# A change to a kernel

A Trainium2 kernel in raw Bass. Each change is traced through the code before it is run; then its result is given, and at the end why.

## The inputs

From the reference program:

~~~python
kernel_name = 'mk_cond_seq_d2_seqx_r4_1e7ce3'
~~~

The reference program's inputs, by name, type and shape:

~~~text
x: float32 [8, 256, 256]
cond_1024: float32 [8, 256]
mask_BxSxSx11_ik0: int32 [8, 256, 256, 11]
L0_cond_W_self: float32 [256, 512]
L0_cond_b_self: float32 [256]
L0_cond_w_bias: float32 [11]
L0_cond_b_bias: float32 []
L0_cond_Wq: float32 [2, 256, 256]
L0_cond_bq: float32 [2, 256]
L0_cond_Wk: float32 [2, 256, 256]
L0_cond_bk: float32 [2, 256]
L0_cond_Wout: float32 [2, 16, 16, 256]
L0_cond_bout: float32 [2, 256]
L1_cond_Wm: float32 [256, 1536]
L1_cond_bm: float32 [1536]
L1_cond_Lam_re: float32 [64]
L1_cond_Lam_im: float32 [64]
L1_cond_B_re: float32 [64, 256]
L1_cond_B_im: float32 [64, 256]
L1_cond_C_re: float32 [256, 64]
L1_cond_C_im: float32 [256, 64]
L1_cond_D_diag: float32 [256]
L1_cond_log_step: float32 [64]
L1_cond_Wc: float32 [256, 512]
L1_cond_bc: float32 [512]
L1_cond_W1: float32 [256, 1024]
L1_cond_b1: float32 [1024]
L1_cond_W2: float32 [1024, 256]
L1_cond_b2: float32 [256]
~~~

## The kernel

This version passes the check below. Parts that the changes do not touch are left out, as marked.

~~~python
from contextlib import ExitStack
import numpy as np
import concourse.bass as bass
from concourse import mybir
F32 = mybir.dt.float32
F32R = mybir.dt.float32r
I32 = mybir.dt.int32
ALU = mybir.AluOpType
ACT = mybir.ActivationFunctionType
AX_X = mybir.AxisListType.X
P = 128
B = 8
N = 256
F = 256
KT = F // P
# ... lines 16 to 19 left out
M = 20
L = 11
HM = H * M
HB = P // G
CH = 6
CR = CH * M
# ... lines 26 to 28 left out
KV = B * M
GB = 4
GR = GB * M
S = 64
FF = 4 * F
FT = FF // P
# ... lines 35 to 48 left out
C_KVSEL = C_BSEL + B
C_TIME = C_KVSEL + KV
C_SIGN = C_TIME + N
C_ROW = C_SIGN + 1
C_ONE = C_ROW + P
C_BIASROW = C_ONE + GR
# ... lines 55 to 58 left out
C_END = C_GSEL + GB * CR
def constants():
# ... lines 61 to 67 left out
    for n, (lo, hi) in enumerate(CHUNK_COLS):
        for r in range(CR):
# ... lines 70 to 75 left out
    for b in range(B):
# ... lines 77 to 79 left out
    gsel = c[:, C_GSEL:C_GSEL + GB * CR].reshape(P, GB, CH, M)
    for b in range(GB):
# ... lines 82 to 87 left out
    c[:, C_ONE:C_ONE + GR] = 1
    c[64, C_BIASROW] = c[96, C_BIASROW] = 1
    return c
def build(nc, dram):
    ctx = ExitStack()
    with ctx:
        def sb(name, shape, dt=F32):
            return ctx.enter_context(nc.sbuf_tensor(name, shape, dt))
        def sem(name):
            return ctx.enter_context(nc.semaphore(name))
# ... lines 98 to 103 left out
        gsel_r = sb("gsel_r", [P, GB, CR], F32R)
# ... lines 105 to 110 left out
        w2 = stage[:, 2:4].rearrange("p a (b n) -> p (a b) n", n=F)
        wself_h, wself_l = sb("wself_h", [P, KT, F], F32R), sb("wself_l", [P, KT, F], F32R)
        wq_h, wq_l = sb("wq_h", [P, KT, D * F], F32R), sb("wq_l", [P, KT, D * F], F32R)
        gl_h, gl_l = sb("gl_h", [P, FT, N], F32R), sb("gl_l", [P, FT, N], F32R)
        wk_h, wk_l, wout_h, wout_l = (g[:, k * FT // 2:(k + 1) * FT // 2].rearrange("p (k a) n -> p k (a n)", k=KT)
                                      for g in (gl_h, gl_l) for k in range(2))
        w1_h, w1_l = sb("w1_h", [P, KT, FF], F32R), sb("w1_l", [P, KT, FF], F32R)
        w2_h, w2_l = sb("w2_h", [P, FT, F], F32R), sb("w2_l", [P, FT, F], F32R)
        NMOD = 8 * KT
        late = sb("late", [P, KT * NMOD * P])
        wmod = late[:, :].rearrange("p (k n) -> p k n", k=KT)
        gl = late[:, 0:FT * N].rearrange("p (k n) -> p k n", n=N)
        aT, cz, ffT, y2 = (late[:, (FT + 2 * k) * N:(FT + 2 * k + 2) * N].rearrange("p (k n) -> p k n", n=N)
                           for k in range(4))
        condT = sb("condT", [P, KT, P])
        rows = sb("rows", [1, F + D * F])
        small = sb("small", [P, 2 * D * KT + NMOD + FT + 2 * KT])
        bq, bk, bmod, b12 = (small[:, a:b] for a, b in (
            (0, D * KT), (D * KT, 2 * D * KT), (2 * D * KT, 2 * D * KT + NMOD),
            (2 * D * KT + NMOD, 2 * D * KT + NMOD + FT + 2 * KT)))
        lbias = sb("lbias", [P, L + 1])
        wbias, bbias = lbias[:, 0:L], lbias[:, L:L + 1]
        xkv = sb("xkv", [P, KT, KV])
        xkv_h, xkv_l = sb("xkv_h", [P, KT, KV], F32R), sb("xkv_l", [P, KT, KV], F32R)
        nzkv = sb("nzkv", [P, KV], F32R)
# ... lines 136 to 143 stand in the diff
        sci = sb("sci", [P, 1], I32)
        bri = sb("bri", [P, 2, F])
        bw = sb("bw", [P, 2, F])
        bt = sb("bt", [P, 3, F])
        bwT = sb("bwT", [P, KT, 2, P])
        cri = sb("cri", [P, 2, F])
        cw = sb("cw", [P, 2, F])
        rot = sb("rot", [P, 2, N])
        mod = sb("mod", [P, NMOD, B])
        par_a = sb("par_a", [P, B, 8])
        par_f = sb("par_f", [P, B, 8])
        pt = sb("pt", [P, 4, KT, B])
# ... lines 156 to 197 left out
        sign = const[:, C_SIGN:C_SIGN + 1]
        fh, fl = v(6), v(7)
        kr, ki, kis, krs = v(23), v(24), v(26), v(27)
        tb = [v[:, k] for v in (res, y2_kept, uT) for k in range(2)]
        ps = ctx.enter_context(nc.psum_tensor("ps", [P, 8, 512], F32))
        ROWS, FEAT, SCORE, PROB, B6, B7 = 0, 1, 2, 4, 6, 7
        VO = PROB, B7
        def bank(n, *dims):
            size = int(np.prod(dims))
            return ps[:, n, 0:size] if len(dims) == 1 else ps[:, n, 0:size].rearrange(
                "p (a b) -> p a b", a=dims[0])
        s_const, s_wselfq, s_rows, s_small, s_lam, s_bri, s_cri, s_wmod = (sem(n) for n in (
# ... lines 210 to 212 left out
        split_order = ("wself", "xkv", "wk", "wq", "wout", "w1", "w2")
        loaded = {n: sem(n + "_loaded") for n in split_order}
        high = sem("high_parts")
        low, low_mlp = sem("low_parts"), sem("low_parts_mlp")
        at = {n: k + 1 for k, n in enumerate(split_order)}
        parts = {"wself": (wself, wself_h, wself_l), "xkv": (xkv, xkv_h, xkv_l), "wk": (wk, wk_h, wk_l),
                 "wq": (wq, wq_h, wq_l), "wout": (wout, wout_h, wout_l), "w1": (w1, w1_h, w1_l),
                 "w2": (w2, w2_h, w2_l)}
        cleared, consts_r, cond_ready, qw_ready, kv_sums, nzkv_ready = (sem(n) for n in (
            "cleared", "consts_rounded", "cond_part_ready", "qw_ready", "kv_sums", "nzkv_ready"))
        skv_ready, skv_hs, skv_ls, kh_ready, kh_copied = (sem(n) for n in (
            "skv_ready", "skv_h_ready", "skv_l_ready", "kh_ready", "kh_copied"))
        vo_ready, vo_hs, vo_ls, vo_spread, vo_copied = (sem(n) for n in (
            "vo_ready", "vo_h_ready", "vo_l_ready", "vo_spread", "vo_copied"))
        mod_ready, mod_copied, params_step = sem("mod_ready"), sem("mod_copied"), sem("params_ready")
        s5_step, turns, rot_ready, bw_ready, cw_ready, bwt_ready, bwt_copied = (sem(n) for n in (
            "s5_step", "turns_ready", "rot_ready", "bw_ready", "cw_ready", "bwt_ready", "bwt_copied"))
        tables_step, weights_step = sem("tables_step"), sem("weights_step")
        turn_parts, b_scales = sem("turn_parts_ready"), sem("b_scales_ready")
# ... lines 232 to 258 left out
        def waited(eng, signal, value):
            if not (isinstance(value, int) and value <= 0):
                eng.wait_ge(signal, value)
        def stepper(eng, chain):
            count = {}
            def step(ins, signal=chain):
                count[signal.name] = count.get(signal.name, 0) + 1
                ins.then_inc(signal, 1)
                eng.wait_ge(signal, count[signal.name])
            return step
        def all_turns(eng, turn):
            turn(2, 1, 0, None)
            with eng.Fori(0, B - 3) as i:
                turn(i + 3, i + 2, i + 1, i)
            turn(None, B - 1, B - 2, B - 3)
            turn(None, None, B - 1, B - 2)
            turn(None, None, None, B - 1)
        @block.sync
        def _(sp):
            def load_xT(u):
                waited(sp, x_low, u)
                sp.dma_start(xT[:], dram["xT"][bass.ds(u, 1)].rearrange("b p k n -> (b p) k n")).then_inc(s_xT, 16)
            def load_adj(u):
                waited(sp, counted, u)
                waited(sp, label_floats, u)
                sp.dma_start(adj[:], dram["adj"][bass.ds(u, 1)].rearrange("b p t l -> (b p) t l")).then_inc(s_adj, 16)
            def load_x(u):
                waited(sp, y_ready, u)
# ... lines 287 to 302 left out
            sp.dma_start(wmod[:], dram["wmod"]).then_inc(s_wmod, 16)
            load_x(0)
            for name, before in (("w1", "wq"), ("w2", "wout")):
                sp.wait_ge(low, at[before])
                if name == "w2":
# ... lines 308 to 315 left out
            with sp.Fori(0, B - 4) as i:
# ... lines 317 to 320 left out
            load_x(B - 1)
            for u in range(B - 4, B):
                store(u)
            sp.wait_ge(s_out, 16 * (GIVEN + B))
        @block.gpsimd
        def _(pool):
            step = stepper(pool, s5_step)
            def exp_steps(out, v, t):
                n, r, q, w = (sc[:, t + k:t + k + 1] for k in range(4))
                step(pool.tensor_scalar(q, v, -87.0, 88.0, ALU.max, ALU.min))
                step(pool.tensor_scalar(n, q, LOG2E, ROUND, ALU.mult, ALU.add))
# ... lines 332 to 336 left out
                step(pool.tensor_scalar(q, r, 1.0 / 5040, 1.0 / 720, ALU.mult, ALU.add))
                for c in (1.0 / 120, 1.0 / 24, 1.0 / 6, 0.5, 1.0, 1.0):
                    step(pool.tensor_scalar(q, q, r, c, ALU.mult, ALU.add))
                step(pool.tensor_scalar(sci[:], n, 127.0, 8388608.0, ALU.add, ALU.mult))
# ... lines 341 to 347 left out
                                   ALU.mult).then_inc(label_weighed, 1)
            def key_blocks(u):
                waited(pool, scored, NT * u)
                keys = kh[:, :, bass.ds(u * M, M)]
                pool.tensor_tensor(kbd[:], keys.unsqueeze(2).broadcast_to([P, D * KT, HB, M]),
                                   const[:, C_KMASK:C_KMASK + HB].unsqueeze(1).unsqueeze(3)
# ... lines 354 to 359 stand in the diff
                                   ALU.mult).then_inc(vbd_ready, 1)
            def probabilities(u, t):
                pool.wait_ge(inverted, NT * u + t + 1)
                pool.tensor_tensor(soft[:, t], soft[:, t], srec[:, t].unsqueeze(2).broadcast_to([P, D * H, M]),
                                   ALU.mult).then_inc(probs_ready, 1)
            def rstd_of(u, k):
                pool.wait_ge(mv_s[k], NT * u + NT)
                pool.tensor_tensor(veps[:, k], mv[:, k, :, 1], eps[:], ALU.add).then_inc(veps_s[k], 1)
# ... lines 368 to 371 left out
            def take_s5_params(u):
                waited(pool, a_ready, KT * u)
                pool.tensor_copy(cur_a[:], par_a[:, bass.ds(u, 1), :].rearrange("p b k -> p (b k)")).then_inc(cur_a_s, 1)
            def take_mlp_params(u):
                waited(pool, m_ready, KT * u)
# ... lines 377 to 384 left out
            def mlp_low_part(name):
                whole, part_h, part_l = parts[name]
                pool.wait_ge(high, at[name])
                pool.tensor_tensor(part_l[:], whole[:], f32(part_h[:]), ALU.subtract).then_inc(low_mlp, 1)
            def turn(un, ua, ub, uc):
# ... lines 390 to 401 left out
                if uc is None:
                    mlp_low_part("w2")
                if ua is not None:
                    probabilities(ua, 0)
                    probabilities(ua, 1)
# ... lines 407 to 423 left out
            step(pool.tensor_scalar(n, th, 1.0 / TWO_PI, ROUND, ALU.mult, ALU.add))
# ... lines 425 to 428 left out
            step(pool.tensor_scalar(r, th, 1.0 / TWO_PI, None, ALU.mult))
            step(pool.tensor_scalar(fh, r, 4096.0, ROUND, ALU.mult, ALU.add))
            step(pool.tensor_scalar(fh, fh, ROUND, 1.0 / 4096, ALU.subtract, ALU.mult))
            step(pool.tensor_tensor(fl, r, fh, ALU.subtract), turn_parts)
            pool.wait_ge(kh_copied, D * KT)
            pool.wait_ge(s_const, 16)
# ... lines 435 to 445 stand in the diff
            step(pool.tensor_tensor(nr, a, cs, ALU.mult))
            step(pool.tensor_scalar(nr, nr, 1.0, None, ALU.subtract))
            step(pool.tensor_tensor(ni, a, sn, ALU.mult))
            step(pool.tensor_tensor(den, lr, lr, ALU.mult))
            step(pool.tensor_tensor(e, li, li, ALU.mult))
            step(pool.tensor_tensor(den, den, e, ALU.add))
            step(pool.tensor_tensor(kr, nr, lr, ALU.mult))
            step(pool.tensor_tensor(e, ni, li, ALU.mult))
            step(pool.tensor_tensor(kr, kr, e, ALU.add))
            step(pool.tensor_tensor(ki, ni, lr, ALU.mult))
            step(pool.tensor_tensor(e, nr, li, ALU.mult))
            step(pool.tensor_tensor(ki, ki, e, ALU.subtract))
            step(pool.memset(c2, -1.0))
            step(pool.tensor_tensor(den, den, c2, ALU.pow))
            step(pool.tensor_tensor(kr, kr, den, ALU.mult))
            step(pool.tensor_tensor(ki, ki, den, ALU.mult))
            step(pool.tensor_tensor(kis, ki, sign, ALU.mult))
            step(pool.tensor_tensor(krs, kr, sign, ALU.mult))
            step(pool.tensor_scalar(krs, krs, -1.0, None, ALU.mult), b_scales)
# ... lines 465 to 471 stand in the diff
        def _(act):
            def tokens_high(u):
                act.wait_ge(s_xT, 16 * u + 16)
                waited(act, feat_ready, u)
                act.activation(x_h[:], xT[:], ACT.Copy).then_inc(x_high, 1)
            def label_float(u):
                act.wait_ge(s_adj, 16 * u + 16)
                waited(act, label_sums, u)
                act.activation(weighed[:], adj[:], ACT.Copy).then_inc(label_floats, 1)
            def features_high(u):
                act.wait_ge(feat_ready, u + 1)
                act.activation(sf_h[:], bank(FEAT, KT, N), ACT.Copy).then_inc(feat_h, 1)
            def queries(u, d):
                act.wait_ge(q_ready, D * u + d + 1)
                for k in range(KT):
                    act.activation(qT[:, d, k], bank(ROWS + d, KT, N)[:, k], ACT.Identity,
                                   bias=bq[:, d * KT + k:d * KT + k + 1]).then_inc(q_copied, 1)
            def additive(u):
                act.wait_ge(addt_ready, u + 1)
                act.activation(addT[:], bank(PROB + 1, NT, P), ACT.Copy).then_inc(addt_copied, 1)
# ... lines 492 to 494 left out
            def transposed(u, t):
                act.wait_ge(pt_ready, NT * u + t + 1)
                act.activation(pT[0:CR, t], ps[0:CR, PROB:PROB + D, 0:NC * P], ACT.Copy).then_inc(pt_copied, 1)
            def s5_input(u):
                act.wait_ge(lnt_ready[0], u + 1)
                act.wait_ge(cur_a_s, u + 1)
                for k in range(KT):
                    act.activation(uT[:, k], bank(B6, KT, N)[:, k], ACT.Identity, bias=cur_a[:, 2 + k:3 + k],
                                   scale=cur_a[:, k:k + 1]).then_inc(u_ready, 1)
            def mlp_input(u):
                act.wait_ge(lnt_ready[1], u + 1)
                act.wait_ge(cur_f_s, u + 1)
                waited(act, m_ls, u)
                for k in range(KT):
                    act.activation(mt[:, k], bank(B6, KT, N)[:, k], ACT.Identity, bias=cur_f[:, 2 + k:3 + k],
                                   scale=cur_f[:, k:k + 1]).then_inc(m_ready, 1)
            def gelus(u, q):
                if q == 0:
                    act.wait_ge(ff_ready, KT * (GIVEN + u))
                act.wait_ge(h_ready, FT // 2 * u + q + 1)
                for k in (2 * q, 2 * q + 1):
                    act.activation(gl[:, k], bank((PROB, B7)[q % 2], 2, N)[:, k % 2], ACT.Gelu_apprx_tanh,
                                   bias=b12[:, k:k + 1]).then_inc(gelu_s, 1)
                act.wait_ge(gelu_s, FT * u + 2 * q + 2)
                act.activation(gl_h[:, 2 * q:2 * q + 2], gl[:, 2 * q:2 * q + 2], ACT.Copy).then_inc(gl_hs, 1)
            def mlp_output(u):
                act.wait_ge(cur_g_s, u + 1)
                for k in range(KT):
# ... lines 523 to 540 stand in the diff
                    keep_y2(uc)
                if ua is not None:
# ... lines 543 to 559 stand in the diff
                if uc is not None:
                    mlp_output(uc)
            def high_part(name):
# ... lines 563 to 571 stand in the diff
            act.dma_start(small[:], dram["small"]).then_inc(s_small, 16)
            act.dma_start(lbias[:], dram["lbias"].broadcast_to([P, L + 1])).then_inc(s_small, 16)
            high_part("wself")
            high_part("xkv")
            tokens_high(0)
            high_part("wk")
            act.dma_start(bri[:], dram["b_ri"]).then_inc(s_bri, 16)
            act.dma_start(cri[:], dram["c_ri"]).then_inc(s_cri, 16)
            act.wait_ge(skv_ready, 1)
            act.activation(skv_h[:], bank(SCORE, KT, KV), ACT.Copy).then_inc(skv_hs, 1)
# ... lines 582 to 584 left out
            for d in range(D):
                act.wait_ge(kh_ready, d + 1)
                for k in range(KT):
                    act.activation(kh[:, d * KT + k], bank(SCORE + 1 + d, KT, KV)[:, k], ACT.Identity,
# ... lines 589 to 597 left out
            exponentials(0, 0)
            exponentials(0, 1)
            for g in range(B // GB):
                act.wait_ge(vo_ready, g + 1)
                act.activation(vo_h[0:GR, g], ps[0:GR, VO[g], :], ACT.Copy).then_inc(vo_hs, 1)
            copy_values(0)
# ... lines 604 to 618 stand in the diff
            def three(out, wh, wl, xh, xl, first, last):
                pe.matmul(out, wh, xh, start=first, stop=False, skip_group_check=True)
                pe.matmul(out, wh, xl, start=False, stop=False, skip_group_check=True)
                return pe.matmul(out, wl, xh, start=False, stop=last, skip_group_check=True)
            def rowsums(u):
                pe.wait_ge(x_high, u + 1)
                pe.wait_ge(x_low, u + 1)
                waited(pe, q_copied, D * KT * u)
                for k in range(KT):
                    for part in (x_h, x_l):
                        last = pe.matmul(bank(ROWS, N), ones_r[:], part[:, k], start=k == 0 and part is x_h,
                                         stop=k == KT - 1 and part is x_l)
                last.then_inc(row_sums, 1)
            def features(u):
                waited(pe, y_ready, u)
                for f in range(KT):
                    for k in range(KT):
                        cols = slice(f * P, (f + 1) * P)
                        three(bank(FEAT, KT, N)[:, f], wself_h[:, k, cols], wself_l[:, k, cols], x_h[:, k], x_l[:, k],
                              f == 0 and k == 0, False)
                pe.wait_ge(nz_ready, u + 1)
                for f in range(KT):
                    last = pe.matmul(bank(FEAT, KT, N)[:, f], qw[:, f * P:(f + 1) * P], nz[:], start=False,
                                     stop=f == KT - 1, skip_group_check=True)
                last.then_inc(feat_ready, 1)
            def queries(u, d):
# ... lines 645 to 647 left out
                for f in range(KT):
                    cols = slice(d * F + f * P, d * F + (f + 1) * P)
                    for k in range(KT):
                        last = three(bank(ROWS + d, KT, N)[:, f], wq_h[:, k, cols], wq_l[:, k, cols],
                                     sf_h[:, k], sf_l[:, k], k == 0, k == KT - 1)
                last.then_inc(q_ready, 1)
            def additive(u):
                pe.wait_ge(add_ready, 2 * u + 2)
                waited(pe, pt_copied, NT * u)
                for t in range(NT):
                    last = pe.transpose(bank(PROB + 1, NT, P)[:, t], addn[:, t].rearrange("p d m -> p (d m)"), ident)
                last.then_inc(addt_ready, 1)
            def scores(u, t):
# ... lines 661 to 665 left out
                for d in range(D):
                    out = ps[:, (SCORE, ROWS)[t] + d, 0:HM]
                    pe.matmul(out, addT[:, t], rep_r[:, d], start=True, stop=False, skip_group_check=True)
                    for k in range(KT):
                        last = pe.matmul(out[:, k * HB * M:(k + 1) * HB * M], qT[:, d, k, rows_t],
                                         kbd[:, d * KT + k].rearrange("p h m -> p (h m)"), start=False,
                                         stop=k == KT - 1, skip_group_check=True)
                last.then_inc(scored, 1)
            def prob_transposes(u, t):
                pe.wait_ge(probs_ready, NT * u + t + 1)
                waited(pe, pt_copied, NT * u + t)
                if t == 0:
                    waited(pe, gelu_s, FT * (u - 1) - 2)
                for d in range(D):
                    rows_of = soft[:, t, d * H:(d + 1) * H].rearrange("p h m -> p (h m)")
                    for c, h in enumerate(CHUNK_HEAD):
                        last = pe.transpose(ps[0:CR, PROB + d, c * P:(c + 1) * P],
                                            rows_of[:, h * M:h * M + CR], ident)
                last.then_inc(pt_ready, 1)
            def own_features(u):
                pe.wait_ge(shifted_s, NT * u + NT)
                for t in range(NT):
                    rows_t = slice(t * P, (t + 1) * P)
                    for k in range(KT):
                        out = ps[:, FEAT, t * F + k * P:t * F + (k + 1) * P]
                        pe.matmul(out, sf_h[:, k, rows_t], ident_r[:], start=t == 0 and k == 0, stop=False,
                                  skip_group_check=True)
                        pe.matmul(out, sf_l[:, k, rows_t], ident_r[:], start=False, stop=False,
                                  skip_group_check=True)
            def attend(u, t):
                if t == 0:
                    pe.wait_ge(vbd_ready, u + 1)
                pe.wait_ge(pt_copied, NT * u + t + 1)
                for d in range(D):
                    for c, (lo, hi) in enumerate(CHUNK_COLS):
                        last = pe.matmul(ps[:, FEAT, t * F + lo:t * F + hi], pT[0:CR, t, d, c * P:(c + 1) * P],
                                         vbd[0:CR, d, lo:hi], start=False,
                                         stop=t == NT - 1 and d == D - 1 and c == NC - 1, skip_group_check=True)
                if t == NT - 1:
                    last.then_inc(attended, 1)
            def ln_transposes(u, n):
                pe.wait_ge(ln_s[n], NT * u + NT)
                if n == 0:
                    waited(pe, m_ready, KT * u)
                for t in range(NT):
                    for k in range(KT):
                        last = pe.transpose(bank(B6, KT, N)[:, k, t * P:(t + 1) * P],
                                            ln[:, n, t, k * P:(k + 1) * P], ident)
                last.then_inc(lnt_ready[n], 1)
            def s5_in(u):
                pe.wait_ge(u_ready, KT * u + KT)
                for s in range(2):
                    for k in range(KT):
                        last = pe.matmul(bank(B6, 2, N)[:, s], bwT[:, k, s], uT[:, k], start=k == 0,
                                         stop=k == KT - 1)
                last.then_inc(bu_ready, 1)
            def s5_out(u):
                pe.wait_ge(cz_s, u + 1)
                for f in range(KT):
                    for s in range(2):
                        last = pe.matmul(bank(B6, KT, N)[:, f], cw[:, s, f * P:(f + 1) * P], cz[:, s],
                                         start=s == 0, stop=s == 1)
                last.then_inc(c_ready, 1)
            def s5_transposes(u):
                pe.wait_ge(a_ready, KT * (u + 1))
                for t in range(NT):
                    for k in range(KT):
                        last = pe.transpose(bank(B6, NT, F)[:, t, k * P:(k + 1) * P],
                                            aT[:, k, t * P:(t + 1) * P], ident)
                last.then_inc(at_ready, 1)
            def mlp_up(u, q):
# ... lines 737 to 741 left out
                if q >= 2:
                    pe.wait_ge(gelu_s, FT * u + 2 * q - 2)
                for j in range(2):
                    cols = slice((2 * q + j) * P, (2 * q + j + 1) * P)
                    for k in range(KT):
                        last = three(bank((PROB, B7)[q % 2], 2, N)[:, j], w1_h[:, k, cols],
                                     w1_l[:, k, cols], m_h[:, k], m_l[:, k], k == 0, k == KT - 1)
                last.then_inc(h_ready, 1)
            def mlp_down(u, q, ua):
                if q == 0 and ua is not None:
                    pe.wait_ge(shifted_s, NT * ua + 1)
                pe.wait_ge(gl_hs, FT // 2 * u + q + 1)
                pe.wait_ge(gl_ls, FT // 2 * u + q + 1)
                for f in range(KT):
                    cols = slice(f * P, (f + 1) * P)
                    for k in (2 * q, 2 * q + 1):
                        last = three(ps[:, SCORE + f, 0:N], w2_h[:, k, cols], w2_l[:, k, cols], gl_h[:, k],
                                     gl_l[:, k], k == 0, k == FT - 1)
                    if q == FT // 2 - 1:
                        last.then_inc(ff_ready, 1)
            def mlp_transposes(u):
                for k in range(KT):
                    pe.wait_ge(ff_copied, KT * (GIVEN + u) + k + 1)
                    for t in range(NT):
# ... lines 766 to 780 stand in the diff
                if ua is not None:
# ... lines 782 to 805 stand in the diff
                    attend(ua, 0)
                if ub is not None:
# ... lines 808 to 819 stand in the diff
            for k in range(KT):
                pe.matmul(bank(B6, F), condT[:, k], wselfq[:, k], start=k == 0, stop=False)
            pe.wait_ge(s_rows, 16)
            pe.wait_ge(s_const, 16)
            pe.matmul(bank(B6, F), const[0:1, C_ROW:C_ROW + P], rows[:, 0:F], start=False, stop=True)\
                .then_inc(cond_ready, 1)
            pe.wait_ge(high, at["xkv"])
            pe.wait_ge(low, at["xkv"])
            for k in range(KT):
                for part in (xkv_h, xkv_l):
                    last = pe.matmul(bank(B7, KV), ones_r[:], part[:, k], start=k == 0 and part is xkv_h,
                                     stop=k == KT - 1 and part is xkv_l)
            last.then_inc(kv_sums, 1)
            rowsums(0)
            for f in range(KT):
                out, cols = bank(SCORE, KT, KV)[:, f], slice(f * P, (f + 1) * P)
                for k in range(KT):
                    three(out, wself_h[:, k, cols], wself_l[:, k, cols], xkv_h[:, k], xkv_l[:, k], k == 0, False)
                if f == 0:
                    pe.wait_ge(qw_ready, 3)
                    pe.wait_ge(nzkv_ready, 4)
                last = pe.matmul(out, qw[:, cols], nzkv[:], start=False, stop=True, skip_group_check=True)
            last.then_inc(skv_ready, 1)
            features(0)
            pe.wait_ge(high, at["wk"])
            pe.wait_ge(low, at["wk"])
            pe.wait_ge(skv_hs, 1)
            pe.wait_ge(skv_ls, 1)
            for d in range(D):
                for f in range(KT):
                    cols = slice(d * F + f * P, d * F + (f + 1) * P)
                    for k in range(KT):
                        last = three(bank(SCORE + 1 + d, KT, KV)[:, f], wk_h[:, k, cols], wk_l[:, k, cols],
                                     skv_h[:, k], skv_l[:, k], k == 0, k == KT - 1)
                last.then_inc(kh_ready, 1)
            pe.wait_ge(high, at["wq"])
# ... lines 856 to 881 stand in the diff
            scores(0, 1)
            pe.wait_ge(high, at["wout"])
            pe.wait_ge(low, at["wout"])
            pe.wait_ge(kh_copied, D * KT)
            for g in range(B // GB):
                out, keys = ps[0:GR, VO[g], :], slice(g * GR, (g + 1) * GR)
                for k in range(KT):
# ... lines 889 to 919 stand in the diff
            def nonzero(u):
                dve.wait_ge(row_sums, u + 1)
                dve.tensor_scalar(nz[0:64], ps[0:64, ROWS, 0:N], 0.0, const[0:64, bass.ds(u + C_BSEL, 1)],
                                  ALU.not_equal, ALU.mult).then_inc(nz_ready, 1)
            def features_low(u):
                dve.wait_ge(feat_h, u + 1)
                dve.tensor_tensor(sf_l[:], bank(FEAT, KT, N), f32(sf_h[:]), ALU.subtract).then_inc(feat_l, 1)
            def label_counts(u):
                dve.wait_ge(s_adj, 16 * u + 16)
                dve.tensor_reduce(count[:], adj[:], AX_X, ALU.add).then_inc(counted, 1)
            def label_biases(u):
# ... lines 931 to 933 left out
                dve.tensor_reduce(vbias[:], weighed[:], AX_X, ALU.add).then_inc(label_sums, 1)
                dve.wait_ge(label_sums, u + 1)
                dve.wait_ge(label_add, 2 * u + 1)
                dve.scalar_tensor_tensor(out=addv[:].rearrange("p t d m -> p (t d m)"), in0=vbias[:],
                                         scalar=bbias[:], in1=masked[:], op0=ALU.add, op1=ALU.add)\
                    .then_inc(label_add, 1)
                dve.wait_ge(label_add, 2 * u + 2)
                waited(dve, addt_ready, u)
# ... lines 942 to 945 left out
            def shift(u, t):
                dve.wait_ge(scored, NT * u + t + 1)
                first = (SCORE, ROWS)[t]
                s = ps[:, first:first + D, 0:HM].rearrange("p d (h m) -> p d h m", m=M)
# ... lines 950 to 954 left out
            def sums(u, t):
                dve.wait_ge(exped, NT * u + t + 1)
                dve.tensor_reduce(ssum[:, t], soft[:, t], AX_X, ALU.add).then_inc(summed, 1)
                dve.wait_ge(summed, NT * u + t + 1)
                dve.reciprocal(srec[:, t], ssum[:, t]).then_inc(inverted, 1)
            def residual(u):
                dve.wait_ge(attended, u + 1)
                dve.wait_ge(s_x, 16 * u + 16)
                dve.scalar_tensor_tensor(out=y[:], in0=bank(FEAT, NT, F), scalar=0.0, in1=x[:], op0=ALU.max,
                                         op1=ALU.add).then_inc(y_ready, 1)
            def statistics(u, n):
                v = (y, y2)[n]
                dve.wait_ge((y_ready, y2_ready)[n], u + 1)
                for t in range(NT):
                    dve.bn_stats(st[:, n, t], v[:, t]).then_inc(stats_s[n], 1)
            def aggregate(u, n, op):
                dve.wait_ge(stats_s[n], NT * u + NT)
                op()
                for t in range(NT):
                    dve.bn_aggr(mv[:, n, t], st[:, n, t]).then_inc(mv_s[n], 1)
# ... lines 975 to 980 left out
            def scan(u):
                dve.wait_ge(bu_ready, u + 1)
                dve.tensor_tensor(bu[:], bank(B6, 2, N), rot[:], ALU.mult).then_inc(bu_turned, 1)
                dve.wait_ge(bu_turned, u + 1)
                dve.tensor_tensor(zin[:], bu[:, 0], bu[:, 1], ALU.add).then_inc(zin_s, 1)
                dve.wait_ge(zin_s, u + 1)
                dve.tensor_tensor_scan(z[:], sc[:, 1:2].broadcast_to([P, N]), zin[:], 0.0, ALU.mult, ALU.add)\
# ... lines 988 to 991 left out
            def gated(u):
                dve.wait_ge(c_ready, u + 1)
                dve.wait_ge(gdu_ready, u + 1)
                for k in range(KT):
                    dve.scalar_tensor_tensor(out=aT[:, k], in0=bank(B6, KT, N)[:, k], scalar=cur_a[:, 4 + k:5 + k],
                                             in1=gdu[:, k], op0=ALU.mult, op1=ALU.add).then_inc(a_ready, 1)
            def s5_residual(u):
                dve.wait_ge(at_ready, u + 1)
                waited(dve, y2_copied, u)
                dve.tensor_tensor(y2[:], bank(B6, NT, F), y[:], ALU.add).then_inc(y2_ready, 1)
            def mlp_high(u):
                dve.wait_ge(m_ready, KT * u + KT)
                waited(dve, h_ready, FT // 2 * u)
# ... lines 1005 to 1008 left out
            def gelu_low(u, q):
                dve.wait_ge(gl_hs, FT // 2 * u + q + 1)
                two = slice(2 * q, 2 * q + 2)
                dve.tensor_tensor(gl_l[:, two], gl[:, two], f32(gl_h[:, two]), ALU.subtract).then_inc(gl_ls, 1)
            def result(u):
                dve.wait_ge(fft_ready, u + 1)
                dve.wait_ge(s_out, 16 * (GIVEN + u))
                dve.tensor_tensor(res[:], bank(B7, NT, F), y2_kept[:], ALU.add).then_inc(res_ready, 1)
            def turn(un, ua, ub, uc):
# ... lines 1018 to 1041 left out
                if ub is not None:
                    s5_residual(ub)
                    statistics(ub, 1)
                    aggregate(ub, 1, lambda: None if ua is None else sums(ua, 1))
# ... lines 1046 to 1050 left out
                if ua is not None:
                    residual(ua)
                    statistics(ua, 0)
                if ub is not None:
                    if ua is None:
                        mlp_low(ub)
                    else:
                        aggregate(ua, 0, lambda: mlp_low(ub))
                if uc is not None:
                    result(uc)
            def low_part(name):
                whole, part_h, part_l = parts[name]
                dve.wait_ge(high, at[name])
# ... lines 1064 to 1069 left out
            dve.tensor_copy(qw[:], bank(B6, F)).then_inc(qw_ready, 1)
            dve.wait_ge(qw_ready, 1)
            for r in (32, 96):
                dve.tensor_tensor(qw[r:r + 32], ps[r:r + 32, B6, 0:F], f32(qw[r:r + 32]), ALU.subtract)\
                    .then_inc(qw_ready, 1)
# ... lines 1075 to 1081 left out
            dve.scalar_tensor_tensor(out=nzkv[0:64], in0=ps[0:64, B7, 0:KV], scalar=0.0,
# ... lines 1083 to 1087 left out
            dve.tensor_tensor(skv_l[:], bank(SCORE, KT, KV), f32(skv_h[:]), ALU.subtract).then_inc(skv_ls, 1)
            low_part("wq")
            features_low(0)
            dve.tensor_copy(ident_r[:], ident).then_inc(consts_r, 1)
            label_counts(0)
            step = stepper(dve, tables_step)
# ... lines 1094 to 1097 left out
            step(dve.tensor_scalar(T(1), T(0), ROUND, ROUND, ALU.add, ALU.subtract))
            step(dve.tensor_tensor(T(0), T(0), T(1), ALU.subtract))
            step(dve.tensor_scalar(T(2), time, fl, None, ALU.mult))
            step(dve.tensor_tensor(T(0), T(0), T(2), ALU.add))
            step(dve.tensor_scalar(T(3), T(0), 0.25, None, ALU.add))
            step(dve.tensor_scalar(T(1), T(0), ROUND, ROUND, ALU.add, ALU.subtract))
            step(dve.tensor_scalar(T(2), T(3), ROUND, ROUND, ALU.add, ALU.subtract))
# ... lines 1105 to 1107 left out
            dve.tensor_copy(rep_r[:].rearrange("p d k -> p (d k)"), const[:, C_REP:C_REP + D * HM]).then_inc(consts_r, 1)
# ... lines 1109 to 1111 left out
            dve.tensor_copy(gsel_r[:].rearrange("p b k -> p (b k)"), const[:, C_GSEL:C_GSEL + GB * CR])\
                .then_inc(consts_r, 1)
            shift(0, 0)
            shift(0, 1)
            for g in range(B // GB):
                sums(0, g)
                dve.wait_ge(vo_hs, g + 1)
# ... lines 1119 to 1124 stand in the diff
                              ALU.add).then_inc(mod_copied, 1)
            dve.wait_ge(mod_copied, 1)
            shift_a, scale_a, gate_a, shift_f, scale_f, gate_f, scale_c, shift_c = (
                mod[:, KT * j:KT * j + KT] for j in range(8))
            pa = [par_a[:, :, KT * j:KT * j + KT].rearrange("p b k -> p k b") for j in range(4)]
            pf = [par_f[:, :, KT * j:KT * j + KT].rearrange("p b k -> p k b") for j in range(4)]
            per_feature = lambda j: b12[:, j:j + KT].unsqueeze(2).broadcast_to([P, KT, B])
            step(dve.tensor_scalar(pa[0], scale_a, 1.0, None, ALU.add))
            step(dve.tensor_copy(pa[1], shift_a))
            step(dve.tensor_copy(pa[2], gate_a))
            step(dve.tensor_tensor(pa[3], gate_a, per_feature(FT + KT), ALU.mult))
            step(dve.tensor_scalar(pt[:, 0], scale_f, 1.0, None, ALU.add))
            step(dve.tensor_scalar(pt[:, 1], scale_c, 1.0, None, ALU.add))
            step(dve.tensor_tensor(pf[0], pt[:, 0], pt[:, 1], ALU.mult))
            step(dve.tensor_tensor(pt[:, 2], shift_c, pt[:, 0], ALU.mult))
# ... lines 1140 to 1160 stand in the diff
           L1_cond_Lam_re, L1_cond_Lam_im, L1_cond_B_re, L1_cond_B_im, L1_cond_C_re, L1_cond_C_im,
           L1_cond_D_diag, L1_cond_log_step, L1_cond_Wc, L1_cond_bc, L1_cond_W1, L1_cond_b1, L1_cond_W2,
           L1_cond_b2):
    import concourse.bacc as bacc
    from concourse.bass_utils import run_bass_kernel_spmd
    def on_rows(a):
# ... lines 1167 to 1174 left out
    pairs = pairs.reshape(B, NT, P, D * M, L).transpose(0, 2, 1, 3, 4).reshape(B, P, NT * D * M, L)
    cond = np.zeros((P, KT, P), np.float32)
    cond[:, :, 0:B] = cond[:, :, 32:32 + B] = on_rows(np.asarray(cond_1024).T)
# ... lines 1178 to 1180 left out
    arrays = {
        "const": constants(),
        "x": x,
        "xT": np.ascontiguousarray(x.reshape(B, N, KT, P).transpose(0, 3, 2, 1)),
# ... lines 1185 to 1188 left out
        "condT": cond,
# ... lines 1190 to 1194 left out
        "wmod": on_rows(np.concatenate([np.asarray(L1_cond_Wm), np.asarray(L1_cond_Wc)], axis=1)),
# ... lines 1196 to 1199 left out
        "w2": on_rows(L1_cond_W2),
# ... lines 1201 to 1206 left out
    dram["out"] = nc.dram_tensor("out", (B, N, F), F32, kind="ExternalOutput").ap()
    build(nc, dram)
    return run_bass_kernel_spmd(nc, [arrays], core_ids=[0]).results[0]["out"]
~~~

## The check

Each version is built for the chip and then run in the instruction-level simulator with its race detector on. The run must end, and the outputs must be finite and agree with the reference within bounds. A version can fail by a data race, a semaphore race, a deadlock, NaN or inf, wrong values, a read of memory that it has not written, or a refusal by the build. The simulator fills memory that was never written with NaN and refuses most reads of bytes that still belong to an earlier tile.

## Change 1, to the kernel above

~~~diff
--- before.py
+++ after.py
@@ -136,8 +136,7 @@
         qw = sb("qw", [P, F], F32R)
         skv_h, skv_l = sb("skv_h", [P, KT, KV], F32R), sb("skv_l", [P, KT, KV], F32R)
         kh = sb("kh", [P, D * KT, KV])
-        vo_h, vo_l = (w2_l[:, k * FT // 2:(k + 1) * FT // 2].rearrange("p (g a) n -> p g (a n)", g=B // GB)
-                      for k in range(2))
+        vo_h, vo_l = (g[:, 0:FT // 2].rearrange("p (g a) n -> p g (a n)", g=B // GB) for g in (gl_h, gl_l))
         vo_all = sb("vo_all", [P, B, D * F])
         lam = sb("lam", [P, 3])
         sc = sb("sc", [P, 40])
@@ -354,6 +353,7 @@
                                    .broadcast_to([P, D * KT, HB, M]), ALU.mult).then_inc(kbd_ready, 1)
             def value_blocks(u):
                 waited(pool, attended, u)
+                pool.wait_ge(vo_copied, u + 1)
                 pool.tensor_tensor(vbd[0:CR, :, :], vo_all[0:CR, bass.ds(u, 1), :]
                                    .rearrange("p b (d f) -> p (b d) f", d=D),
                                    const[0:CR, C_VMASK:C_VMASK + F].unsqueeze(1).broadcast_to([CR, D, F]),
@@ -435,11 +435,10 @@
             key_blocks(0)
             pool.wait_ge(s_small, 16 * 2)
             label_weights(0)
-            pool.wait_ge(vo_copied, 1)
+            probabilities(0, 0)
+            probabilities(0, 1)
             pool.wait_ge(s_const_late, 16)
             value_blocks(0)
-            probabilities(0, 0)
-            probabilities(0, 1)
             pool.wait_ge(rot_ready, 2)
             cs, sn = rot[:, 0, 1:2], rot[:, 1, 1:2]
             nr, ni, den, e, c2 = v(20), v(21), v(22), v(25), v(28)
@@ -465,7 +464,6 @@
             mlp_low_part("w1")
             rstd_of(0, 0)
             x_parts(1)
-            pool.wait_ge(vo_copied, B)
             pool.wait_ge(params_step, 11)
             all_turns(pool, turn)
         @block.scalar
@@ -523,18 +521,24 @@
                     act.wait_ge(ff_ready, KT * (GIVEN + u) + k + 1)
                     act.activation(ffT[:, k], ps[:, SCORE + k, 0:N], ACT.Identity, bias=cur_g[:, 2 + k:3 + k],
                                    scale=cur_g[:, k:k + 1]).then_inc(ff_copied, 1)
+            def copy_values(b):
+                act.wait_ge(vo_spread, b + 1)
+                act.activation(vo_all[0:CR, b], ps[0:CR, B7, :], ACT.Copy).then_inc(vo_copied, 1)
             def keep_y2(u):
                 act.wait_ge(y2_ready, u + 1)
                 act.wait_ge(res_ready, GIVEN + u)
                 act.activation(y2_kept[:], y2[:], ACT.Copy).then_inc(y2_copied, 1)
             def turn(un, ua, ub, uc):
-                if uc is not None:
+                if uc is None:
+                    copy_values(2)
+                else:
                     gelus(uc, 0)
                 if ua is not None:
                     features_high(ua)
                 if ub is not None:
                     s5_input(ub)
                 if uc is None:
+                    copy_values(3)
                     high_part("w2")
                 else:
                     gelus(uc, 1)
@@ -543,17 +547,25 @@
                     queries(ua, 0)
                     queries(ua, 1)
                     additive(ua)
-                if uc is not None:
+                if uc is None:
+                    copy_values(4)
+                    copy_values(5)
+                else:
                     gelus(uc, 2)
                     gelus(uc, 3)
                 if ua is not None:
                     exponentials(ua, 0)
+                if uc is None:
+                    copy_values(6)
                 if un is not None:
                     label_float(un)
                     tokens_high(un)
                 if ua is not None:
                     exponentials(ua, 1)
                     transposed(ua, 0)
+                if uc is None:
+                    copy_values(7)
+                if ua is not None:
                     transposed(ua, 1)
                 if ub is not None:
                     mlp_input(ub)
@@ -563,9 +575,6 @@
                 whole, part_h, _ = parts[name]
                 act.wait_ge(loaded[name], 16)
                 act.activation(part_h[:], whole[:], ACT.Copy).then_inc(high, 1)
-            def copy_values(b):
-                act.wait_ge(vo_spread, b + 1)
-                act.activation(vo_all[0:CR, b], ps[0:CR, (B7, B6)[b % 2], :], ACT.Copy).then_inc(vo_copied, 1)
             act.dma_start(wselfq[:], dram["wselfq"]).then_inc(s_wselfq, 16)
             act.dma_start(condT[:], dram["condT"]).then_inc(s_cond, 16)
             act.dma_start(rows[:], dram["rows"]).then_inc(s_rows, 16)
@@ -604,15 +613,11 @@
             high_part("w1")
             transposed(0, 0)
             transposed(0, 1)
-            copy_values(1)
-            copy_values(2)
-            copy_values(3)
             tokens_high(1)
             label_float(1)
             act.wait_ge(bwt_ready, 1)
-            act.activation(bwT[:].rearrange("p k s q -> p (k s q)"), ps[:, 7, :], ACT.Copy).then_inc(bwt_copied, 1)
-            for b in range(4, B):
-                copy_values(b)
+            act.activation(bwT[:].rearrange("p k s q -> p (k s q)"), ps[:, B6, :], ACT.Copy).then_inc(bwt_copied, 1)
+            copy_values(1)
             all_turns(act, turn)
         @block.tensor
         def _(pe):
@@ -766,15 +771,29 @@
                         last = pe.transpose(bank(B7, NT, F)[:, t, k * P:(k + 1) * P],
                                             ffT[:, k, t * P:(t + 1) * P], ident)
                 last.then_inc(fft_ready, 1)
+            def spread(b):
+                if b == 0:
+                    pe.wait_ge(consts_r, 3)
+                    pe.wait_ge(vo_hs, B // GB)
+                    pe.wait_ge(vo_ls, B // GB)
+                waited(pe, vo_copied, b)
+                out = ps[0:CR, B7, :]
+                pe.matmul(out, gsel_r[0:GR, b % GB], vo_h[0:GR, b // GB], start=True, stop=False)
+                pe.matmul(out, gsel_r[0:GR, b % GB], vo_l[0:GR, b // GB], start=False, stop=True)\
+                    .then_inc(vo_spread, 1)
             def turn(un, ua, ub, uc):
-                if uc is not None:
+                if uc is None:
+                    spread(2)
+                else:
                     mlp_up(uc, 0)
                 if ua is not None:
                     rowsums(ua)
                     features(ua)
                 if ub is not None:
                     ln_transposes(ub, 0)
-                if uc is not None:
+                if uc is None:
+                    spread(3)
+                else:
                     mlp_up(uc, 1)
                 if ub is not None:
                     s5_in(ub)
@@ -782,24 +801,32 @@
                     queries(ua, 0)
                     queries(ua, 1)
                     additive(ua)
-                if uc is not None:
+                if uc is None:
+                    spread(4)
+                else:
                     mlp_up(uc, 2)
                     mlp_up(uc, 3)
                 if ua is not None:
                     scores(ua, 0)
+                if uc is None:
+                    spread(5)
                 if ub is not None:
                     s5_out(ub)
                 if ua is not None:
                     scores(ua, 1)
                 if ub is not None:
                     s5_transposes(ub)
-                if uc is not None:
+                if uc is None:
+                    spread(6)
+                else:
                     mlp_down(uc, 0, ua)
                     mlp_down(uc, 1, ua)
                 if ua is not None:
                     own_features(ua)
                     prob_transposes(ua, 0)
-                if uc is not None:
+                if uc is None:
+                    spread(7)
+                else:
                     mlp_down(uc, 2, ua)
                 if ua is not None:
                     prob_transposes(ua, 1)
@@ -808,12 +835,19 @@
                     ln_transposes(ub, 1)
                 if ua is not None:
                     attend(ua, 1)
-                if uc is not None:
+                if uc is None:
+                    pe.wait_ge(high, at["w2"])
+                    pe.wait_ge(low_mlp, 2)
+                else:
                     mlp_down(uc, 3, ua)
                     mlp_transposes(uc)
-                else:
-                    pe.wait_ge(high, at["w2"])
-                    pe.wait_ge(low_mlp, 2)
+            def modulations(tiles):
+                for j in tiles:
+                    for k in range(KT):
+                        last = pe.matmul(bank(B6, NMOD, B)[:, j], wmod[:, k, j * P:(j + 1) * P],
+                                         condT[:, k, 0:B], start=k == 0, stop=k == KT - 1, skip_group_check=True)
+                if j == NMOD - 1:
+                    last.then_inc(mod_ready, 1)
             pe.wait_ge(cleared, 4)
             pe.wait_ge(s_cond, 16)
             pe.wait_ge(s_wselfq, 16)
@@ -856,26 +890,9 @@
             pe.wait_ge(low, at["wq"])
             queries(0, 0)
             queries(0, 1)
-            def spread(b):
-                if b == 0:
-                    pe.wait_ge(consts_r, 3)
-                    pe.wait_ge(vo_hs, B // GB)
-                    pe.wait_ge(vo_ls, B // GB)
-                if b >= 2:
-                    pe.wait_ge(vo_copied, b - 1)
-                if b == 1:
-                    pe.wait_ge(mod_copied, 1)
-                out = ps[0:CR, (B7, B6)[b % 2], :]
-                pe.matmul(out, gsel_r[0:GR, b % GB], vo_h[0:GR, b // GB], start=True, stop=False)
-                pe.matmul(out, gsel_r[0:GR, b % GB], vo_l[0:GR, b // GB], start=False, stop=True)\
-                    .then_inc(vo_spread, 1)
-            def modulations(tiles):
-                for j in tiles:
-                    for k in range(KT):
-                        last = pe.matmul(bank(B6, NMOD, B)[:, j], wmod[:, k, j * P:(j + 1) * P],
-                                         condT[:, k, 0:B], start=k == 0, stop=k == KT - 1, skip_group_check=True)
-                if j == NMOD - 1:
-                    last.then_inc(mod_ready, 1)
+            pe.wait_ge(s_wmod, 16)
+            pe.wait_ge(qw_ready, 3)
+            modulations(range(0, NMOD // 2))
             additive(0)
             pe.wait_ge(consts_r, 2)
             scores(0, 0)
@@ -889,31 +906,23 @@
                     three(out, skv_h[:, k, keys], skv_l[:, k, keys], wout_h[:, k], wout_l[:, k], k == 0, False)
                 pe.matmul(out, const[0:1, C_ONE:C_ONE + GR], rows[:, F:F + D * F], start=False, stop=True,
                           skip_group_check=True).then_inc(vo_ready, 1)
-            pe.wait_ge(s_wmod, 16)
-            pe.wait_ge(qw_ready, 3)
-            modulations(range(0, NMOD // 2))
             own_features(0)
             spread(0)
             prob_transposes(0, 0)
+            prob_transposes(0, 1)
+            attend(0, 0)
+            attend(0, 1)
             modulations(range(NMOD // 2, NMOD))
-            prob_transposes(0, 1)
             spread(1)
-            attend(0, 0)
-            spread(2)
-            attend(0, 1)
-            spread(3)
             pe.wait_ge(bw_ready, 2)
-            pe.wait_ge(vo_copied, 4)
+            pe.wait_ge(mod_copied, 1)
             for k in range(KT):
                 for s in range(2):
-                    last = pe.transpose(ps[:, B7, (2 * k + s) * P:(2 * k + s + 1) * P], bw[:, s, k * P:(k + 1) * P],
+                    last = pe.transpose(ps[:, B6, (2 * k + s) * P:(2 * k + s + 1) * P], bw[:, s, k * P:(k + 1) * P],
                                         ident)
             last.then_inc(bwt_ready, 1)
+            pe.wait_ge(cw_ready, 2)
             pe.wait_ge(bwt_copied, 1)
-            for b in range(4, B):
-                spread(b)
-            pe.wait_ge(vo_copied, B)
-            pe.wait_ge(cw_ready, 2)
             all_turns(pe, turn)
         @block.vector
         def _(dve):
@@ -1119,6 +1128,21 @@
                 dve.tensor_tensor(vo_l[0:GR, g], ps[0:GR, VO[g], :], f32(vo_h[0:GR, g]), ALU.subtract)\
                     .then_inc(vo_ls, 1)
             label_counts(1)
+            step = stepper(dve, weights_step)
+            dve.wait_ge(b_scales, 1)
+            dve.wait_ge(s_bri, 16)
+            step(dve.tensor_scalar(bt[:, 0], bri[:, 0], kr, None, ALU.mult))
+            step(dve.tensor_scalar(bt[:, 1], bri[:, 1], kis, None, ALU.mult))
+            step(dve.tensor_tensor(bw[:, 0], bt[:, 0], bt[:, 1], ALU.add), bw_ready)
+            step(dve.tensor_scalar(bt[:, 2], bri[:, 0], ki, None, ALU.mult))
+            step(dve.tensor_scalar(bt[:, 1], bri[:, 1], krs, None, ALU.mult))
+            step(dve.tensor_tensor(bw[:, 1], bt[:, 2], bt[:, 1], ALU.add), bw_ready)
+            dve.wait_ge(s_cri, 16)
+            step(dve.tensor_scalar(cw[:, 0], cri[:, 0], sign, -2.0, ALU.mult, ALU.mult), cw_ready)
+            step(dve.tensor_scalar(cw[:, 1], cri[:, 1], -2.0, None, ALU.mult), cw_ready)
+            residual(0)
+            statistics(0, 0)
+            aggregate(0, 0, lambda: None)
             step = stepper(dve, params_step)
             dve.wait_ge(mod_ready, 1)
             dve.tensor_tensor(mod[:], bank(B6, NMOD, B), bmod[:].unsqueeze(2).broadcast_to([P, NMOD, B]),
@@ -1140,21 +1164,6 @@
             step(dve.tensor_tensor(pf[1], pt[:, 2], shift_f, ALU.add))
             step(dve.tensor_copy(pf[2], gate_f))
             step(dve.tensor_tensor(pf[3], gate_f, per_feature(FT), ALU.mult))
-            step = stepper(dve, weights_step)
-            dve.wait_ge(b_scales, 1)
-            dve.wait_ge(s_bri, 16)
-            step(dve.tensor_scalar(bt[:, 0], bri[:, 0], kr, None, ALU.mult))
-            step(dve.tensor_scalar(bt[:, 1], bri[:, 1], kis, None, ALU.mult))
-            step(dve.tensor_tensor(bw[:, 0], bt[:, 0], bt[:, 1], ALU.add), bw_ready)
-            step(dve.tensor_scalar(bt[:, 2], bri[:, 0], ki, None, ALU.mult))
-            step(dve.tensor_scalar(bt[:, 1], bri[:, 1], krs, None, ALU.mult))
-            step(dve.tensor_tensor(bw[:, 1], bt[:, 2], bt[:, 1], ALU.add), bw_ready)
-            dve.wait_ge(s_cri, 16)
-            step(dve.tensor_scalar(cw[:, 0], cri[:, 0], sign, -2.0, ALU.mult, ALU.mult), cw_ready)
-            step(dve.tensor_scalar(cw[:, 1], cri[:, 1], -2.0, None, ALU.mult), cw_ready)
-            residual(0)
-            statistics(0, 0)
-            aggregate(0, 0, lambda: None)
             all_turns(dve, turn)
 def kernel(x, cond_1024, mask_BxSxSx11_ik0, L0_cond_W_self, L0_cond_b_self, L0_cond_w_bias, L0_cond_b_bias,
            L0_cond_Wq, L0_cond_bq, L0_cond_Wk, L0_cond_bk, L0_cond_Wout, L0_cond_bout, L1_cond_Wm, L1_cond_bm,
~~~

### Trace

1. Hunks in order.
- `vo_h, vo_l` move from `w2_l` to `gl_h[:, 0:4]` and `gl_l[:, 0:4]` (FT = 8).
- Pool: `value_blocks` gains `wait_ge(vo_copied, u + 1)`; `probabilities(0, 0/1)` go ahead of `value_blocks(0)`; the waits `vo_copied, 1` and `vo_copied, B` go.
- Scalar: `copy_values` always reads bank B7; copies 2 to 7 move into the turn with `uc is None`; `bwT` is read from B6.
- Tensor: `spread` always uses B7 and waits `vo_copied >= b`; spreads 2 to 7 move into the first turn; the first half of `modulations` goes before `additive(0)`, the second half after `attend(0, 1)`; the `bwt` transposes go to B6 after `mod_copied`.
- Vector: `weights_step` and `residual(0)`, `statistics(0, 0)`, `aggregate(0, 0, ...)` go before the `mod_ready` block.

2. What else lives in the new home of `vo_h` and `vo_l`? The lines are `wk_h, wk_l, wout_h, wout_l = (g[:, k * FT // 2:(k + 1) * FT // 2] ... for g in (gl_h, gl_l) for k in range(2))`. The outer loop is over g, so:
- `wk_h` = `gl_h[:, 0:4]`
- `wk_l` = `gl_h[:, 4:8]`
- `wout_h` = `gl_l[:, 0:4]`
- `wout_l` = `gl_l[:, 4:8]`

Therefore `vo_h` lies on `wk_h` and `vo_l` lies on `wout_h`. With B // GB = 2, slot g of either is two blocks of 256 floats: g = 0 is blocks 0:2, g = 1 is blocks 2:4. `wout_h[:, k]` is blocks 2k:2k+2, so `vo_l[0:80, 0]` covers rows 0 to 79 of `wout_h[:, 0]` exactly.

3. `vo_h` on `wk_h`: is a late reader of `wk_h` possible? Its last readers are the key matmuls ending in `last.then_inc(kh_ready, 1)`. They are issued on the tensor queue before the output group that increments `vo_ready`, and the scalar engine waits `vo_ready, g + 1` before writing. The Trainium skill's TensorE page states that matmuls start and complete in program order, so `vo_ready` = 1 implies that every `wk_h` read has ended. This half closes.

4. `vo_l` on `wout_h`: the last readers are `three(out, skv_h[:, k, keys], skv_l[:, k, keys], wout_h[:, k], wout_l[:, k], k == 0, False)` inside `for g in range(B // GB)`. Both trips g = 0 and g = 1 read `wout_h[:, 0]` and `wout_h[:, 1]` over all 128 partitions. Each trip ends in one `vo_ready` increment, and nothing in the printed loop waits between the trips.

The writer is the vector loop. At g = 0 it does `sums(0, 0)`, `dve.wait_ge(vo_hs, 1)`, then `dve.tensor_tensor(vo_l[0:GR, g], ps[0:GR, VO[g], :], f32(vo_h[0:GR, g]), ALU.subtract)`. `vo_hs` reaches 1 from the scalar copy after `act.wait_ge(vo_ready, 1)`. So the chain into this write starts at the end of trip g = 0 on the tensor engine.

Is there a later edge that covers trip g = 1? `sums(0, 0)` waits `exped >= 1`, which follows the scores, issued before the output loop. `shift(0, 1)` waits `scored >= 2`, also before it. The end of trip 1 is first signalled by `vo_ready` = 2, and its first waiter is the scalar copy for g = 1, which does not precede the vector write for g = 0. No printed wait orders the write of `vo_l` slot 0 after trip 1's reads of `wout_h[:, 0]`. In the earlier version `vo_l` lay in `w2_l`, apart from these reads. The finding stands: a read and a write of the same SBUF bytes that nothing orders.

5. The g = 1 write hits `wout_h[:, 1]` after `vo_hs` = 2, hence after `vo_ready` = 2, so all `wout_h` reads are over. That trip is clean; only slot 0 is exposed. If the write lands early, trip 1's keys for samples 4 to 7 are also multiplied by overwritten weights. If it lands late, the numbers come out right but the ordering is still missing.

6. Bank B7 under `spread`. `spread(0)` waits `vo_hs` and `vo_ls` = 2, covering the last readers of `VO[1]` = B7. `spread(1)` waits `vo_copied` 1, and `spread(7)` waits 7; one buffer is respected. Only the first turn has `uc` None, and `mlp_up` into B7 occurs from the next turn, on the same queue after `spread(7)`. Would `h_ready` writes race with `copy_values(7)`? The scalar queue reads B7 in `copy_values(7)` in the first turn, and the first B7 group is `mlp_up(0, 1)`, which follows `ln_transposes` and other waits. `ln_transposes(1, 0)` needs vector statistics of sample 1, which follow `attended`, which follows `attend(1, 1)`, which follows `transposed(1, 1)`, issued on the scalar engine after `copy_values(7)`. Closed by that chain, the scalar queue being strict FIFO.

7. Bank B6. `modulations` first half waits `qw_ready, 3`, the readers of the old B6 contents. The second half is on the same queue, `mod_ready` is read by the vector add, and the `bwt` transposes wait `mod_copied, 1`. `bwt_copied, 1` is waited before the turns. Ordered.

8. Deadlock in the first turn? The scalar order is copy 2, `features_high`, `s5_input`, copy 3, `high_part("w2")`, queries, `additive`, copies 4 and 5, `exponentials(1, 0)`, copy 6, `label_float`, `tokens_high`, `exponentials(1, 1)`, `transposed(1, 0)`, copy 7, `transposed(1, 1)`, `mlp_input`. The tensor order puts spread 5 after `scores(1, 0)`, spread 6 after `s5_transposes(0)`, and spread 7 after `prob_transposes(1, 0)`. Each copy finds its spread issued without needing a later scalar step. The vector turn's left-out middle lines are not visible, so that part is open but nothing printed forms a cycle.

9. Reuse of `gl_h` and `gl_l` by the gelu: `gelus(0, 0)` waits `h_ready`, which the tensor engine raises after `spread(7)`, so the last `vo_h` and `vo_l` reads are over. Closed.

10. Weighing: the unordered pair of step 4 exists on every schedule and is met in the prologue. Wrong values would need the write to win in time, so they rank below it. A race detector should report the `vo_l` write against the matmul reads of `wout_h` first.

Verdict before the run: it fails with a data race (chance of passing: 5 in 100).

### Result

The version failed with a data race.

~~~text
RaceCondition: Single-core race (core 0)
WRITE(gl_l) without proper synchronization with prior op READ(gl_l) which is PE instruction #127, but this WRITE is only synchronized with PE instructions through #124.
Prior Instruction I-980 :  PE Matmult out=[dt.float32@ps_set+3584:[[4096, 80], [1, 512]]] in=[dt.float32r@gl_l_set:[[2048, 128], [1, 512]], dt.float32r@skv_l_set+80:[[320, 128], [1, 80]]] start_tensor_calc=False stop_tensor_calc=False tile_size=(128, 128) tile_position=(0, 0) 
Current Instruction I-2100 : DVE TensorTensor wait:S[vo_h_ready]>=1 out=[dt.float32r@gl_l_set:[[2048, 80], [1, 512]]] in=[dt.float32@ps_set+2048:[[4096, 80], [1, 512]], dt.float32@gl_h_set:[[2048, 80], [1, 512]]] op=AluOpType.subtract  update:S[vo_l_ready]++1
~~~

## Trying a fix

Step 4 found it: I-2100 writes `gl_l` after `vo_h_ready` >= 1, reaching PE #124; read #127, `skv_l_set+80` into `ps_set+3584` (B7), belongs to trip g = 1. The write needs that trip's end; both `vo_hs` increments supply it without moving `vo_l`.

~~~diff
--- before.py
+++ after.py
@@ -1125,5 +1125,5 @@
             for g in range(B // GB):
                 sums(0, g)
-                dve.wait_ge(vo_hs, g + 1)
+                dve.wait_ge(vo_hs, B // GB)
                 dve.tensor_tensor(vo_l[0:GR, g], ps[0:GR, VO[g], :], f32(vo_h[0:GR, g]), ALU.subtract)\
                     .then_inc(vo_ls, 1)
~~~

The second `vo_hs` increment follows `vo_ready` = 2, so both slots of `vo_l` are written after every read of `wout_h`. The scalar copies and the second output group wait for no `vo_l` write, so the longer wait closes no cycle. The count stays at two. The remaining risk is a second fault hidden behind this one, in the first turn's spreads and copies, where left-out vector and gpsimd lines matter. Chance of passing: 80 in 100.

The patched version passed the check.

The run confirms that the longer wait removes the reported race and that no later fault or deadlock shows; the patched version was not run on a chip. It cures the fault: slot 0 of `vo_l` is now written after the second trip. It gives up the overlap of the slot 0 subtraction with that trip. It also makes that subtraction wait for the scalar copy into slot 1 of `vo_h`, which the cure of this race does not need. A `dve.wait_ge(vo_ready, B // GB)` before the loop, with the old wait `vo_hs, g + 1` kept for the read of `vo_h`, would also order the write after the second trip; that version was not run.

## Why change 1 failed

The message shows the deciding rule at work: a write must be ordered after every earlier read of its bytes, and the signal raised at the end of trip g = 0 (PE #124) does not cover the read in trip g = 1 (PE #127). Before the change the same vector line was safe because `vo_l` lay in `w2_l`. The Trainium skill's page "Trainium Architecture — The Big Picture" calls unsynced concurrent access to the same memory a real hazard; whether the write would overtake the matmul on a chip was not tried.

The trace in hindsight. Step 4 decided it, and step 5 rightly narrows the exposure to slot 0.

Step 8 left the vector turn's unprinted lines open. The patched version passed with the same turn code, so the simulator met no deadlock there, and the B6, B7 and gelu accesses of steps 6, 7 and 9 raised no objection in it. The trace named no second fault, and the run showed none.

To carry over. When a buffer is moved onto bytes that another tensor uses, expand the views to find which tenant holds which bytes. Then check that each write into them is ordered after every earlier read of those bytes, also the reads in loop trips after the one that raised the signal.
